# A change to a kernel

A Trainium2 kernel in raw Bass. Each change is traced through the code before it is run; then its result is given, and at the end why.

## The inputs

From the reference program:

~~~python
kernel_name = 'mk_adj_resnorm_d1_adj_r2_7f86a3'
~~~

The reference program's inputs, by name, type and shape:

~~~text
x: float32 [4096, 128]
adj: float32 [4096, 4096]
L0_gnn_gat_W: float32 [3, 128, 128]
L0_gnn_gat_a: float32 [3, 256, 1]
L0_gnn_edge_Wih: float32 [384, 128]
L0_gnn_edge_Whh: float32 [384, 128]
L0_gnn_edge_bih: float32 [384]
L0_gnn_edge_bhh: float32 [384]
L0_gnn_node_Wih: float32 [384, 128]
L0_gnn_node_Whh: float32 [384, 128]
L0_gnn_node_bih: float32 [384]
L0_gnn_node_bhh: float32 [384]
~~~

## The kernel

This version passes the check below. Parts that the changes do not touch are left out, as marked.

~~~python
import itertools
import numpy as np
from contextlib import ExitStack
import concourse.bass as bass
import concourse.mybir as mybir
P = 128
N = 4096
T = N // P
HEADS = 3
G3 = 3 * P
ALPHA = 0.2
NEG_INF = -9.0e15
EPS = 1e-5
KC = 9
SLOTS = 4 * KC
RND = 5
SEG = N // 4
CAND = 32
GT = 4
NG = T // GT
CH = GT * KC
Q = 32
GP = GT * P
ROW = P + 4
# ... lines 25 to 29 left out
ALU = mybir.AluOpType
ACT = mybir.ActivationFunctionType
AX = mybir.AxisListType
def build(nc, d, out):
    ctx = ExitStack()
    with ctx:
        def sb(name, shape, dt=fp32):
            return ctx.enter_context(nc.sbuf_tensor(name, shape, dt))
        def pb(name, shape, dt=fp32):
            return ctx.enter_context(nc.psum_tensor(name, shape, dt))
        def sem(name):
            return ctx.enter_context(nc.semaphore(name))
        e_dram = nc.dram_tensor("e_rows", (2 * HEADS, N), fp32, kind="Internal").ap()
        table = nc.dram_tensor("table", (N + 1, ROW), fp32, kind="Internal").ap()
        TX = sb("TX", [P, T, ROW])
        X = TX[:, :, 0:P]
        ST = sb("ST", [P, N])
        NST = sb("NST", [P, N])
        E6 = sb("E6", [P, T, 2 * HEADS])
        diag = sb("diag", [P, T])
        W = sb("W", [P, HEADS, P])
        WT = sb("WT", [P, HEADS, P])
        a12 = sb("a12", [P, 2 * HEADS])
        U = sb("U", [P, 4 * HEADS])
# ... lines 54 to 66 left out
        AV = sb("AV", [P, NG, SLOTS])
        MB = sb("MB", [P, NG, 4, SLOTS])
        IDX = sb("IDX", [P, NG, CH])
        TG = sb("TG", [P, NG, CH])
# ... lines 71 to 76 left out
        V = sb("V", [P, GT, CAND])
        I = sb("I", [P, GT, CAND], u32)
        K = sb("K", [P, GT * CAND])
        K0 = sb("K0", [P, GT * CAND])
        Ks = sb("Ks", [P, GT * CAND], u32)
        KK = sb("KK", [P, 2, GT * CAND], u32)
        QK = sb("QK", [P, 2, 2, 4, CAND])
        S = sb("S", [P, 2, 8 * RND])
        Ku = sb("Ku", [P, 2, SLOTS], u32)
        F = sb("F", [P, 4, SLOTS])
        MH = sb("MH", [P, 4, SLOTS])
        QF = sb("QF", [P, 3, GT, KC])
        HS = sb("HS", [P, 2, P])
        EQ = sb("EQ", [P, HEADS, SLOTS])
        ER = sb("ER", [P, 4 * HEADS, SLOTS])
        sm = sb("sm", [P, 3, 4 * HEADS])
        MN = sb("MN", [P, 4, SLOTS])
        WH = sb("WH", [P, HEADS, SLOTS])
        WQ = sb("WQ", [P, GT, KC, HEADS])
# ... lines 96 to 99 left out
        def tick_cell():
            n = next(cells)
            return tick[:, n:n + 1]
        arena = sb("arena", [P, 7 * N + 256])
        def at(start, size):
            assert start + size <= 7 * N + 256
            return arena[:, start:start + size]
        A = [at(r * N, N) for r in range(4)]
# ... lines 108 to 117 left out
        NS = at(at4, HEADS * GP).rearrange("p (h i) -> p h i", h=HEADS)
        SN = at(at4 + HEADS * GP, GP)
        SC1 = [NST[:, k * GP:(k + 1) * GP] for k in range(6)]
        SC2 = [at(at4 + (HEADS + 1 + k) * GP, GP) for k in range(6)]
# ... lines 122 to 126 left out
        gH2 = sb("gH2", [P, 2 * HEADS])
        xg = [sb(f"xg{i}", [P, GP]) for i in range(2)]
        at5 = at4 + (HEADS + 7) * GP
        gs = at(at5, GP)
        yc, *yo = (at(at5 + k * GP, GP).rearrange("p (t f) -> p t f", f=P) for k in (1, 2, 3))
        st6 = sb("st6", [P, GT, 6])
        mv = sb("mv", [P, GT, 2])
        rstd = sb("rstd", [P, GT])
        GR = pb("GR", [P, 4, GP])
        B = [pb(f"B{i}", [P, 4 * P]) for i in range(4)] + [GR[:, 0, :]]
        s_load = sem("s_load")
        s_c = sem("s_c")
        s_cb = sem("s_cb")
        s_u = sem("s_u")
        s_ue = sem("s_ue")
        block = ctx.enter_context(nc.Block())
        g = {k: sem("g_" + k) for k in (
            "ld", "at", "off", "off2", "pm", "mm", "ev", "e", "ed", "eg", "a", "aoff", "ep", "att", "mx",
            "ex", "w", "tr", "cp", "num", "nev", "sup", "sev", "chain")}
        fe, fn, gf = ({k: sem(pre + k) for k in ("gates", "tanh", "pre", "n", "new", "chain")} for pre in ("fe_", "fn_", "gf_"))
        y, gy = ({k: sem(pre + k) for k in ("sum", "tr", "y", "sq", "norm", "out", "chain")} for pre in ("y_", "gy_"))
        s_wsum, s_sn, s_oh2, s_d2a = map(sem, ("s_wsum", "s_sn", "s_oh2", "s_d2a"))
        a_in = [sem(f"a_in{r}") for r in range(4)]
        h_in = [sem(f"h_in{r}") for r in range(2)]
        h2_in = [sem(f"h2_in{r}") for r in range(2)]
        s_max, s_scan, s_chk, s_sel, s_idx, s_mm, s_hev, s_e, s_score, s_zero, s_tab, s_ok, s_okm, s_flag = map(sem, (
            "s_max", "s_scan", "s_chk", "s_sel", "s_idx", "s_mm", "s_hev", "s_e", "s_score", "s_zero", "s_tab", "s_ok", "s_okm", "s_flag"))
        s_half = sem("s_half")
        x_in = [sem(f"x_in{i}") for i in range(2)]
        gx_in = sem("gx_in")
        s_oh = sem("s_oh")
        s_d1 = sem("s_d1")
        s_carry = sem("s_carry")
        s_pool = sem("s_pool")
        s_pidx, s_soft, s_ex, s_d2, s_num, s_ns, s_sup = map(sem, (
            "s_pidx", "s_soft", "s_ex", "s_d2", "s_num", "s_ns", "s_sup"))
        LOADS = 16 * 14
        def arrived_x(eng, n, par):
            eng.wait_ge(x_in[par], (n - par) * 8 + 16)
        def arrived(eng, G, par):
            eng.wait_ge(h2_in[par], (G - par) * (8 * CH) + 16 * CH)
        def gates(pe, s, n, k, src, x):
            pe.wait_ge(s["pre"], n + 1)
            for b in range(2):
                nc.tensor.matmul(GR[:, b, :], Wi[:, k, b * P:(b + 1) * P], src, start=True, stop=False)
                nc.tensor.matmul(GR[:, b, :], Wh[:, k, b * P:(b + 1) * P], x, start=False, stop=True)
            nc.tensor.matmul(GR[:, 2, :], Wi[:, k, 2 * P:], src, start=True, stop=True)
            nc.tensor.matmul(GR[:, 3, :], Wh[:, k, 2 * P:], x, start=True, stop=True).then_inc(s["gates"], 1)
        def gates_act(act, s, n, k, sc, for_pool=False):
            act.wait_ge(s["gates"], n + 1)
            act.wait_ge(s["new"], n + 1)
            nc.scalar.activation(sc[0], GR[:, 0, :], ACT.Tanh, scale=0.5, bias=gb[:, k, 0:1])
            last = nc.scalar.activation(sc[1], GR[:, 1, :], ACT.Tanh, scale=0.5, bias=gb[:, k, 1:2])
            if for_pool:
                last.then_inc(s["chain"], 1)
                act.wait_ge(s["chain"], n + 1)
                nc.scalar.activation(sc[1], sc[1], ACT.Identity, scale=0.5, bias=half[:, 0:1])
                nc.scalar.activation(sc[3], GR[:, 2, :], ACT.Identity, bias=gb[:, k, 2:3])
            nc.scalar.activation(sc[2], GR[:, 3, :], ACT.Identity, scale=0.5, bias=gb[:, k, 3:4]).then_inc(s["tanh"], 1)
        def cand_act(act, s, n, k, sc, for_pool=False):
            act.wait_ge(s["pre"], n + 2)
            if for_pool:
                nc.scalar.activation(sc[5], sc[4], ACT.Tanh).then_inc(s["n"], 1)
            else:
                nc.scalar.activation(sc[5], sc[4], ACT.Tanh, bias=gb[:, k, 2:3]).then_inc(s["n"], 1)
        def cand_dve(dve, s, n, sc):
            dve.wait_ge(s["tanh"], n + 1)
            nc.vector.scalar_tensor_tensor(sc[4], sc[0], 1.0, sc[2], ALU.add, ALU.mult).then_inc(s["chain"], 1)
            dve.wait_ge(s["chain"], 3 * n + 1)
            nc.vector.tensor_tensor(sc[4], sc[4], GR[:, 2, :], ALU.add).then_inc(s["pre"], 1)
        def new_dve(dve, s, n, sc, x, dest):
            dve.wait_ge(s["n"], n + 1)
            nc.vector.tensor_tensor(sc[4], x, sc[5], ALU.subtract).then_inc(s["chain"], 1)
            dve.wait_ge(s["chain"], 3 * n + 2)
            nc.vector.scalar_tensor_tensor(sc[4], sc[1], 1.0, sc[4], ALU.add, ALU.mult).then_inc(s["chain"], 1)
            dve.wait_ge(s["chain"], 3 * n + 3)
            nc.vector.scalar_tensor_tensor(dest, sc[4], 0.5, sc[5], ALU.mult, ALU.add).then_inc(s["new"], 1)
        def sum_dve(dve, s, n, G, node, made):
            dve.wait_ge(*made)
            nc.vector.tensor_tensor(gs, node, ST[:, bass.ds(G * GP, GP)], ALU.add).then_inc(s["sum"], 1)
        def back_pe(pe, s, n):
            pe.wait_ge(s["sum"], n + 1)
            pe.wait_ge(s["y"], n + 1)
            for r in range(GT):
                last = nc.tensor.transpose(B[3][:, r * P:(r + 1) * P], gs[:, r * P:(r + 1) * P], ident[:, :])
            last.then_inc(s["tr"], 1)
        def y_dve(dve, s, n, G):
            dve.wait_ge(s["tr"], n + 1)
            dve.wait_ge(s["norm"], n + 1)
            for r in range(GT):
                last = nc.vector.scalar_tensor_tensor(yc[:, r, :], B[3][:, r * P:(r + 1) * P], diag[:, bass.ds(G * GT + r, 1)],
                                                      TX[:, bass.ds(G * GT + r, 1), 0:P].rearrange("p a f -> p (a f)"), ALU.mult, ALU.add)
            last.then_inc(s["chain"], 1)
            dve.wait_ge(s["chain"], 3 * n + 1)
            nc.vector.memset(tick_cell(), 0.0)
            for r in range(GT):
                last = nc.vector.bn_stats(st6[:, r, :], yc[:, r, :])
            last.then_inc(s["chain"], 1)
            dve.wait_ge(s["chain"], 3 * n + 2)
            nc.vector.memset(tick_cell(), 0.0)
            for r in range(GT):
                last = nc.vector.bn_aggr(mv[:, r, :], st6[:, r, :])
            last.then_inc(s["y"], 1)
        def dev_act(act, s, n):
            act.wait_ge(s["y"], n + 2)
            nc.scalar.activation(rstd[:, :], mv[:, :, 1], ACT.Sqrt, bias=eps[:, 0:1]).then_inc(s["sq"], 1)
        def norm_dve(dve, s, n, par):
            dve.wait_ge(s["sq"], n + 1)
            nc.vector.reciprocal(rstd[:, :], rstd[:, :]).then_inc(s["chain"], 1)
            dve.wait_ge(s["chain"], 3 * n + 3)
            dve.wait_ge(s["out"], 16 * n + 16)
            for r in range(GT):
                last = nc.vector.tensor_scalar(yo[par][:, r, :], yc[:, r, :], mv[:, r, 0:1], rstd[:, r:r + 1], ALU.subtract, ALU.mult)
            last.then_inc(s["norm"], 1)
        def store(sp, s, n, par):
            sp.wait_ge(s["norm"], n + 2)
            sp.dma_start(out.rearrange("(t p) f -> p t f", p=P)[:, bass.ds(n * GT, GT), :], yo[par]).then_inc(s["out"], 16)
        def rest(eng, run):
            eng.wait_ge(s_flag, 1)
            with eng.If(eng.value_load(flag[0:1, 0:1], min_val=0, max_val=1) > 0):
                run()
        @block.sync
        def _(sp):
            with nc.allow_non_contiguous_dma(reason="small"):
                sp.dma_start(TX[:, :, 0:P], d["x1"][1:N + 1, :].rearrange("(t p) f -> p t f", p=P)).then_inc(s_load, 16)
                sp.dma_start(iota[:, :], d["iota"]).then_inc(s_load, 16)
# ... lines 253 to 264 left out
            def load_adj(G):
                for r in range(GT):
                    t = G * GT + r
                    sp.wait_ge(s_scan, t + 1)
                    sp.wait_ge(s_chk, t + 1)
                    sp.dma_start(A[r], d["adj"][bass.ds(t * P, P), :]).then_inc(a_in[r], 16)
            def load_x(G, par, done):
                sp.wait_ge(done, G + 1)
                sp.dma_start(xg[par][:, :], d["xT"][:, bass.ds(G * GP, GP)]).then_inc(x_in[par], 16)
            load_adj(0)
            with sp.Fori(0, NG // 2 - 1) as it:
                for u in range(2):
                    load_adj(it * 2 + 1 + u)
                    load_x(it * 2 + u, u, fe["new"])
            load_adj(NG - 1)
            load_x(NG - 2, 0, fe["new"])
            load_x(NG - 1, 1, fe["new"])
            sp.wait_ge(s_zero, 1)
            sp.dma_start(table[0:1, :], zrow[0:1, :]).then_inc(s_tab, 16)
            sp.wait_ge(s_score, 1)
            for k in range(4):
                sp.dma_start(table[1 + k * 8 * P:1 + (k + 1) * 8 * P, :].rearrange("(t p) f -> p t f", p=P), TX[:, k * 8:(k + 1) * 8, :]).then_inc(s_tab, 16)
            sp.wait_ge(fe["new"], NG + 2)
            load_x(0, 0, fn["new"])
            with sp.Fori(0, NG // 2 - 1) as it:
                for u in range(2):
                    load_x(it * 2 + 1 + u, 1 - u, fn["new"])
                    store(sp, y, it * 2 + u, u)
            load_x(NG - 1, 1, fn["new"])
            store(sp, y, NG - 2, 0)
            store(sp, y, NG - 1, 1)
            sp.wait_ge(y["out"], 16 * (NG + 2))
            def general():
                sp.dma_start(off, d["off"]).then_inc(g["ld"], 16)
                adjT = d["adjT"].rearrange("(j p) i -> p j i", p=P)
                with sp.Fori(0, T) as t:
                    sp.wait_ge(g["mm"], t + 1)
                    sp.dma_start(gA[:, :].rearrange("p (j i) -> p j i", i=P), adjT[:, :, bass.ds(t * P, P)]).then_inc(g["at"], 16)
                sp.wait_ge(g["ed"], T + 1)
                with nc.allow_non_contiguous_dma(reason="the scores as rows"):
                    for k in range(2 * HEADS):
                        sp.dma_start(e_dram[k, :].rearrange("(t p) -> p t", p=P), E6[:, :, k]).then_inc(g["eg"], 16)
                sp.wait_ge(g["eg"], 16 * 2 * HEADS)
                with sp.Fori(0, T) as t:
                    sp.wait_ge(g["w"], t * HEADS + 1)
                    sp.dma_start(gA[:, :], d["adj"][bass.ds(t * P, P), :]).then_inc(g["a"], 16)
                    for h in range(HEADS):
                        sp.wait_ge(g["att"], t * HEADS + h + 1)
                        sp.dma_start(gEp[:, :], e_dram[h:h + 1, :].to_broadcast([P, N])).then_inc(g["ep"], 16)
                        sp.dma_start(gEm[:, :], e_dram[HEADS + h:HEADS + h + 1, :].to_broadcast([P, N])).then_inc(g["ep"], 16)
                with sp.Fori(0, NG) as G:
                    sp.wait_ge(gf["new"], G * 2 + 1)
                    sp.dma_start(xg[0][:, :], d["xT"][:, bass.ds(G * GP, GP)]).then_inc(gx_in, 16)
                    store(sp, gy, G, 0)
                sp.wait_ge(gy["out"], 16 * (NG + 1))
            rest(sp, general)
        @block.gpsimd
        def _(pool):
            nc.gpsimd.memset(ones[:, :], 1.0).then_inc(s_c, 1)
            nc.gpsimd.memset(eps[:, :], EPS).then_inc(s_c, 1)
            nc.gpsimd.memset(half[:, :], 0.5).then_inc(s_c, 1)
            pool.sem_inc(fe["pre"], 1)
            pool.sem_inc(fe["new"], 2)
            nc.gpsimd.memset(TX[:, :, P:], 0.0).then_inc(s_c, 1)
            nc.gpsimd.memset(ptick[:, :], 0.0).then_inc(s_carry, 1)
# ... lines 330 to 332 left out
            def carry(n):
                pool.wait_ge(s_carry, n + 1)
                nc.gpsimd.tensor_tensor(ptick[0:1, 1:2], ptick[0:1, 0:1], ptick[0:1, 0:1], ALU.add).then_inc(s_carry, 1)
            def tt(o, a, b, op, s):
                return nc.gpsimd.tensor_tensor(o, a, b, op).then_inc(s, 1)
            def cand_pool(n):
                pool.wait_ge(fe["tanh"], n + 1)
                tt(SC1[4], SC1[0], SC1[2], ALU.mult, s_pool)
                pool.wait_ge(s_pool, n * 4 + 1)
                tt(SC1[4], SC1[4], SC1[2], ALU.add, s_pool)
                pool.wait_ge(s_pool, n * 4 + 2)
                tt(SC1[4], SC1[4], SC1[3], ALU.add, fe["pre"])
            def new_pool(n, par):
                pool.wait_ge(fe["n"], n + 1)
                tt(SC1[4], xg[par][:, :], SC1[5], ALU.subtract, s_pool)
                pool.wait_ge(s_pool, n * 4 + 3)
                tt(SC1[4], SC1[4], SC1[1], ALU.mult, s_pool)
                pool.wait_ge(s_pool, n * 4 + 4)
                tt(ST[:, bass.ds(n * GP, GP)], SC1[4], SC1[5], ALU.add, fe["new"])
# ... lines 352 to 371 left out
            pool.wait_ge(s_mm, T + 8)
            with pool.Fori(0, NG // 2) as it:
                for par in range(2):
                    pool.wait_ge(s_num, it * 2 * GT + par * GT + 4)
# ... lines 376 to 379 left out
                    for n in range(CH):
                        pool.indirect_dma_start(HG2[par][:, n, :], None, table, bass.IndirectOffsetOnAxis(idx[par][:, n:n + 1], axis=0),
                                                bounds_check=last_row, oob_is_err=False).then_inc(h2_in[par], 16)
        @block.vector
        def _(dve):
            dve.sem_inc(g["w"], 1)
            dve.sem_inc(g["att"], 1)
            for s in (y, gy):
                dve.sem_inc(s["y"], 1)
                dve.sem_inc(s["norm"], 1)
            for s in (fn, gf):
                dve.sem_inc(s["pre"], 1)
            dve.sem_inc(fn["new"], 2)
            dve.sem_inc(gf["new"], 1)
            dve.sem_inc(y["out"], 32)
            dve.sem_inc(gy["out"], 16)
            dve.sem_inc(s_scan, 4)
            dve.sem_inc(g["ed"], 1)
            dve.wait_ge(s_load, LOADS)
            for k in range(2):
                nc.vector.tensor_tensor(gb[:, k, 0:2], bT[:, 2 * k, 0:2], bT[:, 2 * k + 1, 0:2], ALU.add).then_inc(s_cb, 1)
                nc.vector.tensor_copy(gb[:, k, 2:3], bT[:, 2 * k, 2:3]).then_inc(s_cb, 1)
                nc.vector.tensor_scalar(gb[:, k, 3:4], bT[:, 2 * k + 1, 2:3], 0.5, None, ALU.mult).then_inc(s_cb, 1)
            dve.wait_ge(s_cb, 6)
            nc.vector.tensor_scalar(gb[:, :, 0:2], gb[:, :, 0:2], 0.5, None, ALU.mult).then_inc(s_cb, 1)
            dve.wait_ge(s_u, 1)
            for k, o in ((0, 0), (3, 3), (6, 3), (9, 0)):
                last = nc.vector.tensor_copy(U[:, k:k + 3], B[2][:, o:o + 3])
            last.then_inc(s_ue, 1)
            def chain(sem, base):
                count = [0]
                def done(ins, wait=True):
                    ins.then_inc(sem, 1)
                    count[0] += 1
                    if wait:
                        dve.wait_ge(sem, base + count[0])
                return done, count
            def carry():
                nc.vector.memset(tick_cell(), 0.0)
            SEL = 65
            def select(it, par):
                G = it * 2 + par
# ... lines 422 to 432 left out
                KF = KK[:, :, :].bitcast(fp32)
# ... lines 434 to 498 left out
            dve.wait_ge(s_chk, T + 4)
            done, count = chain(s_ok, 0)
            done(nc.vector.tensor_reduce(chk[:, 0:1], MB[:, :, :, :].rearrange("p a b s -> p (a b s)"), AX.X, ALU.add), False)
            done(nc.vector.tensor_scalar(E6[:, :, 0], diag[:, :], 0.0, None, ALU.is_gt))
            done(nc.vector.tensor_tensor(E6[:, :, 1], sgn[:, :, 0], E6[:, :, 0], ALU.subtract))
            done(nc.vector.tensor_reduce(chk[:, 1:2], E6[:, :, 1], AX.X, ALU.add), False)
            done(nc.vector.tensor_reduce(chk[:, 3:4], sgn[:, :, 1], AX.X, ALU.add))
            nc.vector.tensor_tensor(chk[:, 2:3], chk[:, 1:2], chk[:, 0:1], ALU.subtract).then_inc(s_okm, 1)
            dve.wait_ge(s_okm, 2)
            done(nc.vector.tensor_scalar(chk[0:1, 4:5], B[3][0:1, 0:1], 0.0, None, ALU.not_equal))
            nc.vector.scalar_tensor_tensor(flag[0:1, 0:1], B[3][0:1, 1:2], 0.0, chk[0:1, 4:5], ALU.not_equal, ALU.max).then_inc(s_flag, 1)
            dve.wait_ge(s_e, T)
            EB = B[2][:, 0:T * HEADS].rearrange("p (t h) -> p t h", h=HEADS)
            done(nc.vector.tensor_scalar(E6[:, :, 0:HEADS], EB, ALPHA, None, ALU.mult))
            nc.vector.tensor_tensor(TX[:, :, P:P + HEADS], E6[:, :, 0:HEADS], EB, ALU.max).then_inc(s_score, 1)
            dve.wait_ge(s_score, 1)
            SOFT = 43
            def softmax(G, par):
                done, count = chain(s_soft, G * SOFT)
                arrived(dve, G, par)
                H = HG2[par].rearrange("p (t k) f -> p t k f", k=KC)
                B4 = lambda x: x[:, :, :].rearrange("p (b h) s -> p b h s", h=HEADS)
                for q in range(4):
                    for t in range(GT):
                        o = EQ[Q * t:Q * (t + 1), :, :].rearrange("p h (k q) -> p k h q", q=4)[:, :, :, q]
                        done(nc.vector.tensor_copy(o, H[Q * q:Q * (q + 1), t, :, P:P + HEADS]), q == 3 and t == GT - 1)
                mb = MB[:, bass.ds(G, 1), :, :].rearrange("p a b s -> p (a b) s")
                each_head = lambda x: x.unsqueeze(2).to_broadcast([P, 4, HEADS, SLOTS])
                each_row = lambda x: x.unsqueeze(1).to_broadcast([P, 4, HEADS, SLOTS])
                done(nc.vector.tensor_scalar(MN[:, :, :], mb, 1.0, -NEG_INF, ALU.subtract, ALU.mult), False)
                done(nc.vector.tensor_tensor(B4(ER), each_row(EQ[:, :, :]), each_head(mb), ALU.mult))
                done(nc.vector.tensor_tensor(B4(ER), B4(ER), each_head(MN[:, :, :]), ALU.add))
                done(nc.vector.tensor_reduce(sm[:, 0, :], ER[:, :, :], AX.X, ALU.max))
                nc.vector.tensor_tensor(ER[:, :, :], ER[:, :, :], sm[:, 0, :].unsqueeze(2).to_broadcast([P, 4 * HEADS, SLOTS]), ALU.subtract).then_inc(s_ex, 1)
                done(nc.vector.tensor_copy(tgt[:, :], TG[:, bass.ds(G, 1), :].rearrange("p a c -> p (a c)")), False)
                dve.wait_ge(s_ex, 2 * G + 2)
                done(nc.vector.tensor_reduce(sm[:, 1, :], ER[:, :, :], AX.X, ALU.add))
                done(nc.vector.tensor_tensor(B4(ER), B4(ER), each_head(mb), ALU.mult), False)
                done(nc.vector.reciprocal(sm[:, 2, :], sm[:, 1, :]))
                done(nc.vector.tensor_tensor(ER[:, :, :], ER[:, :, :], sm[:, 2, :].unsqueeze(2).to_broadcast([P, 4 * HEADS, SLOTS]), ALU.mult))
                done(nc.vector.tensor_reduce(WH[:, :, :], B4(ER).rearrange("p b h s -> p h s b"), AX.X, ALU.add))
                av = AV[:, bass.ds(G, 1), :].to_broadcast([P, HEADS, SLOTS])
                done(nc.vector.tensor_tensor(WH[:, :, :], WH[:, :, :], av, ALU.mult))
                for q in range(4):
                    for t in range(GT):
                        i_ = WH[Q * t:Q * (t + 1), :, :].rearrange("p h (k q) -> p k h q", q=4)[:, :, :, q]
                        done(nc.vector.tensor_copy(WQ[Q * q:Q * (q + 1), t, :, :], i_), q == 3 and t == GT - 1)
                assert count[0] == SOFT, count[0]
            def spread(t, r):
                dve.wait_ge(s_num, t + 7)
                of = tgt[:, r * KC:(r + 1) * KC].unsqueeze(2).to_broadcast([P, KC, P])
                nc.vector.tensor_tensor(OH2[r % 2], iota[:, :].unsqueeze(1).to_broadcast([P, KC, P]), of, ALU.is_equal).then_inc(s_oh2, 1)
                dve.wait_ge(s_oh2, t + 1)
                nc.vector.tensor_tensor(D2[r % 2][:, :, 0, :], OH2[r % 2], WQ[:, r, :, 0:1].to_broadcast([P, KC, P]), ALU.mult).then_inc(s_d2, 1)
            def step(G, par, last):
                m = G - 1
                softmax(G, par)
                if last:
                    cand_dve(dve, fn, m, SC2)
                spread(G * GT, 0)
                if last:
                    new_dve(dve, fn, m, SC2, xg[1 - par][:, :], gs)
                    sum_dve(dve, y, m, m, gs, (fn["new"], m + 3))
                spread(G * GT + 1, 1)
                spread(G * GT + 2, 2)
                if last:
                    y_dve(dve, y, m, m)
                spread(G * GT + 3, 3)
                if last:
                    norm_dve(dve, y, m, 1 - par)
            dve.wait_ge(fe["new"], NG + 2)
            step(0, 0, False)
            with dve.Fori(0, NG // 2 - 1) as it:
                step(it * 2 + 1, 1, True)
                step(it * 2 + 2, 0, True)
            step(NG - 1, 1, True)
            cand_dve(dve, fn, NG - 1, SC2)
            new_dve(dve, fn, NG - 1, SC2, xg[1][:, :], gs)
            sum_dve(dve, y, NG - 1, NG - 1, gs, (fn["new"], NG + 2))
            y_dve(dve, y, NG - 1, NG - 1)
            norm_dve(dve, y, NG - 1, 1)
            def general():
                dve.wait_ge(y["out"], 16 * (NG + 2))
                dve.wait_ge(g["ld"], 16)
                with dve.Fori(0, T) as t:
                    dve.wait_ge(g["at"], 16 * (t + 1))
                    blk = gA[:, bass.ds(t * P, P)]
                    nc.vector.tensor_tensor(blk, blk, off, ALU.mult).then_inc(g["off"], 1)
                    dve.wait_ge(g["off"], t + 1)
                    nc.vector.tensor_scalar(gB[:, :], gA[:, :], 0.0, None, ALU.is_gt)
                    nc.vector.tensor_scalar(gC[:, :], gA[:, :], 0.0, None, ALU.is_lt).then_inc(g["pm"], 1)
                    dve.wait_ge(g["e"], t + 1)
                    nc.vector.tensor_scalar(gH2[:, :], B[4][:, 0:6], ALPHA, None, ALU.mult).then_inc(g["off2"], 1)
                    dve.wait_ge(g["off2"], t + 1)
                    nc.vector.tensor_tensor(E6[:, bass.ds(t, 1), :].rearrange("p a f -> p (a f)"), B[4][:, 0:6], gH2[:, :], ALU.max).then_inc(g["ed"], 1)
                with dve.Fori(0, T) as t:
                    dve.wait_ge(g["a"], 16 * (t + 1))
                    blk = gA[:, bass.ds(t * P, P)]
                    nc.vector.tensor_tensor(blk, blk, off, ALU.mult).then_inc(g["aoff"], 1)
                    dve.wait_ge(g["aoff"], t + 1)
                    for h in range(HEADS):
                        i = t * HEADS + h
                        c = [0]
                        def link(ins):
                            ins.then_inc(g["chain"], 1)
                            c[0] += 1
                            dve.wait_ge(g["chain"], i * 5 + c[0])
                        dve.wait_ge(g["ep"], 32 * (i + 1))
                        dve.wait_ge(g["tr"], 8 * i + 1)
                        link(nc.vector.scalar_tensor_tensor(gB[:, :], gA[:, :], 0.0, gEp[:, :], ALU.is_gt, ALU.mult))
                        link(nc.vector.scalar_tensor_tensor(gC[:, :], gA[:, :], 0.0, gEm[:, :], ALU.is_lt, ALU.mult))
                        nc.vector.tensor_tensor(gB[:, :], gB[:, :], gC[:, :], ALU.add).then_inc(g["att"], 1)
                        dve.wait_ge(g["att"], i + 2)
                        link(nc.vector.tensor_scalar(gC[:, :], gA[:, :], 0.0, NEG_INF, ALU.is_equal, ALU.mult))
                        link(nc.vector.tensor_tensor(gB[:, :], gB[:, :], gC[:, :], ALU.add))
                        nc.vector.tensor_reduce(gmx[:, 1:2], gB[:, :], AX.X, ALU.max, negate=True).then_inc(g["mx"], 1)
                        dve.wait_ge(g["ex"], i + 1)
                        link(nc.vector.reciprocal(gmx[:, 3:4], gmx[:, 2:3]))
                        nc.vector.scalar_tensor_tensor(gB[:, :], gB[:, :], gmx[:, 3:4], gA[:, :], ALU.mult, ALU.mult).then_inc(g["w"], 1)
                with dve.Fori(0, NG) as G:
                    cand_dve(dve, gf, G * 2, SC2)
                    dve.wait_ge(gx_in, 16 * (G + 1))
                    new_dve(dve, gf, G * 2, SC2, xg[0][:, :], ST[:, bass.ds(G * GP, GP)])
                    cand_dve(dve, gf, G * 2 + 1, SC2)
                    new_dve(dve, gf, G * 2 + 1, SC2, xg[0][:, :], gs)
                    sum_dve(dve, gy, G, G, gs, (gf["new"], G * 2 + 3))
                    y_dve(dve, gy, G, G)
                    norm_dve(dve, gy, G, 0)
            rest(dve, general)
        @block.scalar
        def _(act):
            act.sem_inc(g["ev"], 1)
            act.sem_inc(g["cp"], 1)
            act.sem_inc(g["nev"], 1)
            act.sem_inc(g["sev"], 1)
            act.sem_inc(s_chk, 4)
            act.sem_inc(s_hev, 2)
            act.sem_inc(s_ns, 2)
            def count_signs(t, r):
                act.wait_ge(s_chk, t + 4)
                nc.scalar.activation(junk, A[r], ACT.Sign, accum_out=sgn[:, bass.ds(t, 1), 0:1].rearrange("p a b -> p (a b)")).then_inc(s_half, 1)
                act.wait_ge(s_half, t + 1)
                nc.scalar.activation(junk, A[r], ACT.Relu, scale=-1.0, accum_out=sgn[:, bass.ds(t, 1), 1:2].rearrange("p a b -> p (a b)")).then_inc(s_chk, 1)
            def weigh(G, par):
                for r in range(GT):
                    act.wait_ge(s_oh, G * GT + r + 1)
                    for c in range(KC):
                        last = nc.scalar.activation(D1[r][:, c, 0, :], D1[r][:, c, 1, :], ACT.Copy, scale=vQ[par][:, r * KC + c:r * KC + c + 1])
                    last.then_inc(s_d1, 1)
            def evict(t, r):
                act.wait_ge(s_mm, t + 9)
                nc.scalar.activation(ST[:, bass.ds(t * P, P)], B[r % 2][:, 0:P], ACT.Copy)
                nc.scalar.activation(HS[:, r % 2, :], B[r % 2][:, P:2 * P], ACT.Copy).then_inc(s_hev, 1)
            def step1(G, par, edge, ahead):
                weigh(G, par)
                if edge:
                    gates_act(act, fe, G - 1, 0, SC1, True)
                for r in range(GT):
                    t = G * GT + r
                    if ahead:
                        act.wait_ge(a_in[r], 16 * (G + 2))
                        count_signs(t + GT, r)
                    evict(t, r)
                    if edge and r == 0:
                        cand_act(act, fe, G - 1, 0, SC1, True)
            for r in range(GT):
                act.wait_ge(a_in[r], 16)
# ... lines 666 to 668 left out
            step1(0, 0, False, True)
            with act.Fori(0, NG // 2 - 1) as it:
                step1(it * 2 + 1, 1, True, True)
                step1(it * 2 + 2, 0, True, True)
            step1(NG - 1, 1, True, False)
            gates_act(act, fe, NG - 1, 0, SC1, True)
            cand_act(act, fe, NG - 1, 0, SC1, True)
            def spread(t, r):
                act.wait_ge(s_oh2, t + 1)
                for c in range(KC):
                    for h in range(1, HEADS):
                        last = nc.scalar.activation(D2[r % 2][:, c, h, :], OH2[r % 2][:, c, :], ACT.Copy, scale=WQ[:, r, c, h:h + 1])
                last.then_inc(s_d2a, 1)
            def evict2(t, r):
                act.wait_ge(s_num, t + 9)
                nc.scalar.activation(NS[:, :, r * P:(r + 1) * P], B[r % 2][:, 0:G3].rearrange("p (h i) -> p h i", h=HEADS), ACT.Copy).then_inc(s_ns, 1)
            def mean_heads(G):
                act.wait_ge(s_wsum, G + 1)
                nc.scalar.activation(SN, B[2][:, :], ACT.Copy, scale=1.0 / HEADS).then_inc(s_sn, 1)
            def step2(G, last):
                m = G - 1
                if last:
                    mean_heads(m)
                act.wait_ge(s_ex, 2 * G + 1)
                nc.scalar.activation(ER[:, :, :], ER[:, :, :], ACT.Exp).then_inc(s_ex, 1)
                if last:
                    gates_act(act, fn, m, 1, SC2)
                t = G * GT
                spread(t, 0)
                if last:
                    cand_act(act, fn, m, 1, SC2)
                spread(t + 1, 1)
                evict2(t, 0)
                spread(t + 2, 2)
                evict2(t + 1, 1)
                if last:
                    dev_act(act, y, m)
                spread(t + 3, 3)
                evict2(t + 2, 2)
                evict2(t + 3, 3)
            step2(0, False)
            with act.Fori(0, NG // 2 - 1) as it:
                step2(it * 2 + 1, True)
                step2(it * 2 + 2, True)
            step2(NG - 1, True)
            mean_heads(NG - 1)
            gates_act(act, fn, NG - 1, 1, SC2)
            cand_act(act, fn, NG - 1, 1, SC2)
            dev_act(act, y, NG - 1)
            def general():
                with act.Fori(0, T) as t:
                    act.wait_ge(g["mm"], t + 2)
                    nc.scalar.activation(ST[:, bass.ds(t * P, P)], B[0][:, 0:P], ACT.Copy)
                    nc.scalar.activation(gH[:, :], B[0][:, P:G3], ACT.Copy).then_inc(g["ev"], 1)
                with act.Fori(0, T) as t:
                    for h in range(HEADS):
                        i = t * HEADS + h
                        act.wait_ge(g["mx"], i + 1)
                        nc.scalar.activation(gB[:, :], gB[:, :], ACT.Exp, bias=gmx[:, 1:2], accum_out=gmx[:, 2:3]).then_inc(g["ex"], 1)
                        for q in range(8):
                            act.wait_ge(g["tr"], 8 * i + q + 2)
                            nc.scalar.activation(gW[:, q * 512:(q + 1) * 512], B[q % 2][:, :], ACT.Copy).then_inc(g["cp"], 1)
                        act.wait_ge(g["num"], i + 1)
                        nc.scalar.activation(gN[:, h, :], B[2][:, 0:P], ACT.Copy).then_inc(g["nev"], 1)
                    act.wait_ge(g["sup"], t + 1)
                    nc.scalar.activation(NST[:, bass.ds(t * P, P)], B[3][:, 0:P], ACT.Copy, scale=1.0 / HEADS).then_inc(g["sev"], 1)
                with act.Fori(0, NG) as G:
                    for k in range(2):
                        gates_act(act, gf, G * 2 + k, k, SC2)
                        cand_act(act, gf, G * 2 + k, k, SC2)
                    dev_act(act, gy, G)
            rest(act, general)
        @block.tensor
        def _(pe):
# ... lines 743 to 745 left out
            pe.sem_inc(g["tr"], 1)
# ... lines 747 to 753 left out
            def edge_gates(G, par):
                pe.wait_ge(s_hev, G * GT + GT + 2)
                arrived_x(pe, G, par)
                gates(pe, fe, G, 0, ST[:, bass.ds(G * GP, GP)], xg[par][:, :])
# ... lines 758 to 770 left out
            sums(0, 0, False)
            with pe.Fori(0, NG // 2 - 1) as it:
                sums(it * 2 + 1, 1, True)
                sums(it * 2 + 2, 0, True)
# ... lines 775 to 778 left out
            def heads(t, r, rows):
                pe.wait_ge(s_d2, t + 1)
                pe.wait_ge(s_d2a, t + 1)
                pe.wait_ge(s_ns, t + 1)
                for c in range(KC):
                    last = nc.tensor.matmul(B[r % 2][:, 0:G3], rows(r, c), D2[r % 2][:, c, :, :].rearrange("p h i -> p (h i)"), start=(c == 0), stop=(c == KC - 1))
                last.then_inc(s_num, 1)
            def node(G, par):
                pe.wait_ge(s_ns, G * GT + GT + 2)
                for h in range(HEADS):
                    last = nc.tensor.matmul(B[2][:, :], W[:, h, :], NS[:, h, :], start=(h == 0), stop=(h == HEADS - 1))
                last.then_inc(s_wsum, 1)
                pe.wait_ge(s_sn, G + 1)
                arrived_x(pe, G + NG, par)
                gates(pe, fn, G, 1, SN, xg[par][:, :])
            def step(G, par, last):
                if last:
                    node(G - 1, 1 - par)
                rows = lambda r, c: HG2[par][:, r * KC + c, 0:P]
                t = G * GT
                heads(t, 0, rows)
                heads(t + 1, 1, rows)
                if last:
                    back_pe(pe, y, G - 1)
                heads(t + 2, 2, rows)
                heads(t + 3, 3, rows)
            pe.wait_ge(s_score, 1)
            pe.wait_ge(fe["pre"], NG + 1)
            step(0, 0, False)
            with pe.Fori(0, NG // 2 - 1) as it:
                step(it * 2 + 1, 1, True)
                step(it * 2 + 2, 0, True)
            step(NG - 1, 1, True)
            node(NG - 1, 1)
            back_pe(pe, y, NG - 1)
            def general():
                pe.wait_ge(g["ld"], 16)
                with pe.Fori(0, T) as t:
                    pe.wait_ge(g["pm"], t + 1)
                    pe.wait_ge(g["ev"], t + 1)
                    for k, src in enumerate((gA, gB, gC)):
                        for j in range(T):
                            last = nc.tensor.matmul(B[0][:, k * P:(k + 1) * P], X[:, j, :], src[:, j * P:(j + 1) * P], start=(j == 0), stop=(j == T - 1))
                    last.then_inc(g["mm"], 1)
                    pe.wait_ge(g["ev"], t + 2)
                    pe.wait_ge(g["ed"], t + 1)
                    nc.tensor.matmul(B[4][:, 0:6], gH[:, 0:P], U[:, 0:6], start=True, stop=False)
                    nc.tensor.matmul(B[4][:, 0:6], gH[:, P:], U[:, 6:12], start=False, stop=True).then_inc(g["e"], 1)
                with pe.Fori(0, T) as t:
                    for h in range(HEADS):
                        i = t * HEADS + h
                        pe.wait_ge(g["w"], i + 2)
                        for q in range(8):
                            if q < 2:
                                pe.wait_ge(g["cp"], 8 * i + 1)
                            else:
                                pe.wait_ge(g["cp"], 8 * i + q)
                            for j in range(4):
                                last = nc.tensor.transpose(B[q % 2][:, j * P:(j + 1) * P], gB[:, (4 * q + j) * P:(4 * q + j + 1) * P], ident[:, :])
                            last.then_inc(g["tr"], 1)
                        pe.wait_ge(g["cp"], 8 * i + 8 + 1)
                        pe.wait_ge(g["nev"], i + 1)
                        for j in range(T):
                            last = nc.tensor.matmul(B[2][:, 0:P], X[:, j, :], gW[:, j * P:(j + 1) * P], start=(j == 0), stop=(j == T - 1))
                        last.then_inc(g["num"], 1)
                    pe.wait_ge(g["nev"], (t + 1) * HEADS + 1)
                    pe.wait_ge(g["sev"], t + 1)
                    for h in range(HEADS):
                        last = nc.tensor.matmul(B[3][:, 0:P], W[:, h, :], gN[:, h, :], start=(h == 0), stop=(h == HEADS - 1))
                    last.then_inc(g["sup"], 1)
                with pe.Fori(0, NG) as G:
                    pe.wait_ge(g["sev"], T + 1)
                    pe.wait_ge(gx_in, 16 * (G + 1))
                    for k, src in enumerate((ST, NST)):
                        gates(pe, gf, G * 2 + k, k, src[:, bass.ds(G * GP, GP)], xg[0][:, :])
                    back_pe(pe, gy, G)
            rest(pe, general)
def kernel(x, adj, L0_gnn_gat_W, L0_gnn_gat_a, L0_gnn_edge_Wih, L0_gnn_edge_Whh, L0_gnn_edge_bih, L0_gnn_edge_bhh,
# ... lines 857 to 864 left out
    arrays = {
# ... lines 866 to 872 left out
        "iota": np.tile(np.arange(P, dtype=np.float32), (P, 1)),
        "rq": quad % Q,
        "bounds": np.tile(np.stack([np.arange(4), np.arange(1, 5)]).astype(np.float32) * N, (P, 1, 1)),
        "seg1": np.tile(np.repeat(np.arange(4, dtype=np.float32) * SEG + 1, 8), (P, GT)) + quad // Q * N,
# ... lines 877 to 879 left out
    d = {k: nc.dram_tensor("in_" + k, v.shape, mybir.dt.from_np(v.dtype), kind="ExternalInput").ap() for k, v in arrays.items()}
    out = nc.dram_tensor("out", (N, P), fp32, kind="ExternalOutput").ap()
# ... lines 882 to 885 left out
~~~

## The check

Each version is built for the chip and then run in the instruction-level simulator with its race detector on. The run must end, and the outputs must be finite and agree with the reference within bounds. A version can fail by a data race, a semaphore race, a deadlock, NaN or inf, wrong values, a read of memory that it has not written, or a refusal by the build. The simulator fills memory that was never written with NaN and refuses most reads of bytes that still belong to an earlier tile.

## Change 1, to the kernel above

~~~diff
--- before.py
+++ after.py
@@ -286,11 +286,11 @@
                 sp.dma_start(table[1 + k * 8 * P:1 + (k + 1) * 8 * P, :].rearrange("(t p) f -> p t f", p=P), TX[:, k * 8:(k + 1) * 8, :]).then_inc(s_tab, 16)
             sp.wait_ge(fe["new"], NG + 2)
             load_x(0, 0, fn["new"])
-            with sp.Fori(0, NG // 2 - 1) as it:
+            load_x(1, 1, fn["new"])
+            with sp.Fori(1, NG // 2) as it:
                 for u in range(2):
-                    load_x(it * 2 + 1 + u, 1 - u, fn["new"])
-                    store(sp, y, it * 2 + u, u)
-            load_x(NG - 1, 1, fn["new"])
+                    load_x(it * 2 + u, u, fn["new"])
+                    store(sp, y, it * 2 + u - 2, u)
             store(sp, y, NG - 2, 0)
             store(sp, y, NG - 1, 1)
             sp.wait_ge(y["out"], 16 * (NG + 2))
@@ -513,7 +513,7 @@
             nc.vector.tensor_tensor(TX[:, :, P:P + HEADS], E6[:, :, 0:HEADS], EB, ALU.max).then_inc(s_score, 1)
             dve.wait_ge(s_score, 1)
             SOFT = 43
-            def softmax(G, par):
+            def softmax(G, par, between):
                 done, count = chain(s_soft, G * SOFT)
                 arrived(dve, G, par)
                 H = HG2[par].rearrange("p (t k) f -> p t k f", k=KC)
@@ -531,6 +531,7 @@
                 done(nc.vector.tensor_reduce(sm[:, 0, :], ER[:, :, :], AX.X, ALU.max))
                 nc.vector.tensor_tensor(ER[:, :, :], ER[:, :, :], sm[:, 0, :].unsqueeze(2).to_broadcast([P, 4 * HEADS, SLOTS]), ALU.subtract).then_inc(s_ex, 1)
                 done(nc.vector.tensor_copy(tgt[:, :], TG[:, bass.ds(G, 1), :].rearrange("p a c -> p (a c)")), False)
+                between()
                 dve.wait_ge(s_ex, 2 * G + 2)
                 done(nc.vector.tensor_reduce(sm[:, 1, :], ER[:, :, :], AX.X, ALU.add))
                 done(nc.vector.tensor_tensor(B4(ER), B4(ER), each_head(mb), ALU.mult), False)
@@ -550,33 +551,32 @@
                 nc.vector.tensor_tensor(OH2[r % 2], iota[:, :].unsqueeze(1).to_broadcast([P, KC, P]), of, ALU.is_equal).then_inc(s_oh2, 1)
                 dve.wait_ge(s_oh2, t + 1)
                 nc.vector.tensor_tensor(D2[r % 2][:, :, 0, :], OH2[r % 2], WQ[:, r, :, 0:1].to_broadcast([P, KC, P]), ALU.mult).then_inc(s_d2, 1)
-            def step(G, par, last):
-                m = G - 1
-                softmax(G, par)
-                if last:
-                    cand_dve(dve, fn, m, SC2)
+            def finish(m, par):
+                y_dve(dve, y, m, m)
+                norm_dve(dve, y, m, par)
+            def new_and_sum(m, par):
+                new_dve(dve, fn, m, SC2, xg[par][:, :], gs)
+                sum_dve(dve, y, m, m, gs, (fn["new"], m + 3))
+            def step(G, par, node, done):
+                softmax(G, par, lambda: finish(G - 2, par) if done else None)
                 spread(G * GT, 0)
-                if last:
-                    new_dve(dve, fn, m, SC2, xg[1 - par][:, :], gs)
-                    sum_dve(dve, y, m, m, gs, (fn["new"], m + 3))
                 spread(G * GT + 1, 1)
                 spread(G * GT + 2, 2)
-                if last:
-                    y_dve(dve, y, m, m)
+                if node:
+                    cand_dve(dve, fn, G - 1, SC2)
                 spread(G * GT + 3, 3)
-                if last:
-                    norm_dve(dve, y, m, 1 - par)
+                if node:
+                    new_and_sum(G - 1, 1 - par)
             dve.wait_ge(fe["new"], NG + 2)
-            step(0, 0, False)
-            with dve.Fori(0, NG // 2 - 1) as it:
-                step(it * 2 + 1, 1, True)
-                step(it * 2 + 2, 0, True)
-            step(NG - 1, 1, True)
+            step(0, 0, False, False)
+            step(1, 1, True, False)
+            with dve.Fori(1, NG // 2) as it:
+                step(it * 2, 0, True, True)
+                step(it * 2 + 1, 1, True, True)
+            finish(NG - 2, 0)
             cand_dve(dve, fn, NG - 1, SC2)
-            new_dve(dve, fn, NG - 1, SC2, xg[1][:, :], gs)
-            sum_dve(dve, y, NG - 1, NG - 1, gs, (fn["new"], NG + 2))
-            y_dve(dve, y, NG - 1, NG - 1)
-            norm_dve(dve, y, NG - 1, 1)
+            new_and_sum(NG - 1, 1)
+            finish(NG - 1, 1)
             def general():
                 dve.wait_ge(y["out"], 16 * (NG + 2))
                 dve.wait_ge(g["ld"], 16)
@@ -685,33 +685,36 @@
             def mean_heads(G):
                 act.wait_ge(s_wsum, G + 1)
                 nc.scalar.activation(SN, B[2][:, :], ACT.Copy, scale=1.0 / HEADS).then_inc(s_sn, 1)
-            def step2(G, last):
+            def step2(G, node, done):
                 m = G - 1
-                if last:
-                    mean_heads(m)
+                t = G * GT
                 act.wait_ge(s_ex, 2 * G + 1)
                 nc.scalar.activation(ER[:, :, :], ER[:, :, :], ACT.Exp).then_inc(s_ex, 1)
-                if last:
-                    gates_act(act, fn, m, 1, SC2)
-                t = G * GT
+                if node:
+                    evict2(t - 1, 3)
+                if done:
+                    dev_act(act, y, G - 2)
                 spread(t, 0)
-                if last:
-                    cand_act(act, fn, m, 1, SC2)
+                if node:
+                    mean_heads(m)
                 spread(t + 1, 1)
                 evict2(t, 0)
                 spread(t + 2, 2)
+                if node:
+                    gates_act(act, fn, m, 1, SC2)
                 evict2(t + 1, 1)
-                if last:
-                    dev_act(act, y, m)
                 spread(t + 3, 3)
+                if node:
+                    cand_act(act, fn, m, 1, SC2)
                 evict2(t + 2, 2)
-                evict2(t + 3, 3)
-            step2(0, False)
-            with act.Fori(0, NG // 2 - 1) as it:
-                step2(it * 2 + 1, True)
-                step2(it * 2 + 2, True)
-            step2(NG - 1, True)
+            step2(0, False, False)
+            step2(1, True, False)
+            with act.Fori(1, NG // 2) as it:
+                step2(it * 2, True, True)
+                step2(it * 2 + 1, True, True)
+            evict2(T - 1, 3)
             mean_heads(NG - 1)
+            dev_act(act, y, NG - 2)
             gates_act(act, fn, NG - 1, 1, SC2)
             cand_act(act, fn, NG - 1, 1, SC2)
             dev_act(act, y, NG - 1)
@@ -783,25 +786,28 @@
                 for c in range(KC):
                     last = nc.tensor.matmul(B[r % 2][:, 0:G3], rows(r, c), D2[r % 2][:, c, :, :].rearrange("p h i -> p (h i)"), start=(c == 0), stop=(c == KC - 1))
                 last.then_inc(s_num, 1)
-            def node(G, par):
+            def times_w(G):
                 pe.wait_ge(s_ns, G * GT + GT + 2)
                 for h in range(HEADS):
                     last = nc.tensor.matmul(B[2][:, :], W[:, h, :], NS[:, h, :], start=(h == 0), stop=(h == HEADS - 1))
                 last.then_inc(s_wsum, 1)
+            def node_gates(G, par):
                 pe.wait_ge(s_sn, G + 1)
                 arrived_x(pe, G + NG, par)
                 gates(pe, fn, G, 1, SN, xg[par][:, :])
-            def step(G, par, last):
-                if last:
-                    node(G - 1, 1 - par)
+            def step(G, par, node):
                 rows = lambda r, c: HG2[par][:, r * KC + c, 0:P]
                 t = G * GT
                 heads(t, 0, rows)
+                if node:
+                    times_w(G - 1)
                 heads(t + 1, 1, rows)
-                if last:
-                    back_pe(pe, y, G - 1)
+                if node:
+                    node_gates(G - 1, 1 - par)
                 heads(t + 2, 2, rows)
                 heads(t + 3, 3, rows)
+                if node:
+                    back_pe(pe, y, G - 1)
             pe.wait_ge(s_score, 1)
             pe.wait_ge(fe["pre"], NG + 1)
             step(0, 0, False)
@@ -809,7 +815,8 @@
                 step(it * 2 + 1, 1, True)
                 step(it * 2 + 2, 0, True)
             step(NG - 1, 1, True)
-            node(NG - 1, 1)
+            times_w(NG - 1)
+            node_gates(NG - 1, 1)
             back_pe(pe, y, NG - 1)
             def general():
                 pe.wait_ge(g["ld"], 16)
~~~

### Trace

1. Hunks in order.
   - SP: `load_x(1, 1, ...)` is hoisted, the loop becomes `Fori(1, NG // 2)`, and stores lag by two groups (`xg`, `x_in`, `yo`, `y["out"]`).
   - DVE softmax: a `between()` callback is placed before the `s_ex` wait.
   - DVE step: `finish` (y and norm) of group G-2 runs in that callback. `cand_dve` follows spread 2 and new/sum follows spread 3 (`SC2`, `gs`, `yc`, `rstd`, `B[3]`, GR bank 2).
   - ACT: Exp comes first, then the late `evict2(t - 1, 3)`, `dev_act(G - 2)`, and `mean_heads`, `gates_act` and `cand_act` spread through the step (`NS`, `SN`, `B[1]`, `B[2]`).
   - PE: `node` is split into `times_w` and `node_gates`, and `back_pe` moves to the end of the step.

2. Trip counts. NG=8, T=32. DVE and ACT run steps 0, 1, then it=1..3 giving 2..7. PE still runs 0, then 1..6, then 7. `finish` covers 0..5 in steps 2..7, then 6 and 7 after them. SP issues x 0,1, then (x2, store0, x3, store1), (x4, store2, x5, store3), (x6, store4, x7, store5), store6, store7. All eight are covered. Parities: `finish(G - 2, par)` and `xg[1 - par]` for G-1 both match. The lowest index, it*2+u-2, is 0 at it=1.

3. Are the tick cells exhausted? `tick_cell()` is called while the code is traced. Earlier, outside the general path, `y_dve` was traced twice in the loop, once in the last step and once after it, four times. Now `finish` is traced twice in the loop and twice after. The count is equal, so the unseen length of `tick` is not stressed.

4. Is `NS` overwritten before `times_w` reads it? `evict2(t)` leaves `s_ns` = t+3, starting from 2. `times_w(G-1)` waits for 4G+2, which is exactly `evict2(4G-1,3)`, now in ACT step G. The next writer is `evict2(t, 0)`, after `mean_heads(m)` on ACT, which waits `s_wsum` >= m+1. That increment sits on the last `times_w` matmul. Closed for all G; at the end `evict2(31,3)` makes 34, and `times_w(7)` waits for 34.

5. Banks 0 and 1: `heads(t,0)` needs `s_ns` >= 4G+1, so `evict2(4G-2)` is done. `heads(t+1,1)` needs 4G+2, the late eviction. `heads(t+2)` needs 4G+3 and `heads(t+3)` needs 4G+4, both from evictions in the same step. Each bank is evicted before it is rewritten.

6. Bank 2 and `SN`: `times_w(m)` follows `node_gates(m-1)`, which waited `s_sn` >= m, so the ACT read of `B[2]` is over. `mean_heads(m)` overwrites `SN` after `s_wsum`; the Trainium skill's TensorE page says matmuls complete in program order, so `gates(m-1)` has finished with `SN`. For m=0, PE waited `s_score`, behind the DVE reads of the scores.

7. GR banks: `gates(n)` waits `fn["pre"]` >= n+1. The start value is 1 and `cand_dve(n-1)` raises it to n+1, after `tanh` closed the ACT reads. At n=0, `pe.wait_ge(fe["pre"], NG + 1)` covers the first pass.

8. `gates_act(m)` rewrites `SC2[1]`. Does `fn["new"]` >= m+1 protect it? No: from 2, `new_dve(m-1)` leaves m+2, so this wait only proves m-2. In step G, however, ACT already waited `s_ex` >= 2G+1, issued by DVE in softmax(G), after `sum_dve(m-1)` waited for `new` = m+2. At the tail no Exp comes between: `new_dve(6)` against `gates_act(7)`. There `dev_act(act, y, NG - 2)` stands first and waits y >= 8, raised by `y_dve(6)` after `sum_dve(6)` waited `new` = 9. Closed. `SC2[4]` and `SC2[5]` are covered by the same order plus `n` and `pre`.

9. `gs`: `new_dve(m)` overwrites what `back_pe(m-1)` reads. For m=1, step 2 runs `finish(0)` first, whose `y_dve` waits `tr` >= 1. For m=6, `finish(5)` in step 7 waits `tr` >= 6. For m=7, `finish(6)` stands before it and waits `tr` >= 7. Closed.

10. `B[3]`, `yc`, `mv`, `rstd`: `back_pe(n)` waits y >= n+1, so `y_dve(n-1)` has read `B[3]`. `y_dve(n)` waits `norm` >= n+1, so `yc` and `mv` are free, and `dev_act(n)` waits y >= n+2, behind it. The chain counts 3n+1, 3n+2, 3n+3 stay contiguous because `finish` runs whole. `fn["chain"]` likewise gets one from cand and two from new, in order.

11. Does the callback disturb softmax? It touches neither `s_soft` nor `ER`, `EQ`, `MN`, `tgt`. The name `done` in `step` is a bool, while softmax has its own local. SOFT stays 43. `WQ` is rewritten only after `s_ex` = 2G+2, and Exp(G) follows all scaling copies of the prior step in the strict FIFO ACT queue.

12. `xg`: `load_x(n)` waits `fn["new"]` >= n+1, meaning `new_dve(n-2)` is done, which lies behind `gates(n-2)`. x0 and x1 are admitted by the starting 2, and SP first waits `fe["new"]` >= NG+2, so the first pass has released both buffers. `x_in` is one semaphore per parity with one load in flight.

13. `yo`: `norm_dve(n)` waits `out` >= 16n+16 from 32; n=2 needs 48, store 0. Stores n-2 and n-1 share the semaphore, and the Trainium skill's DMA page warns that a later DMA's increments can fill an earlier count. Can store n-1 be in flight at that wait? It is issued after `norm(n-1)`, one whole step earlier in the middle trips. At the tail, store 6 can be in flight when `norm_dve(7)` waits 128, while store 5 was issued a step-7 body earlier. The distances are the old ones: norm(6) and norm(7) were already separated only by the tail. A small residual risk remains.

14. Deadlock walk, step G.
    - DVE subtracts; ACT does Exp and `evict2(t-1)`, then `dev_act` needs `y_dve(G-2)`, which needs `back_pe(G-2)` at the end of PE step G-1. That needs `sum(G-2)`, already issued by DVE.
    - DVE norm takes `sq`, then spread 0, then `heads(t)`, `times_w`, `mean_heads`, `heads(t+1)` and `node_gates`.
    - DVE spread 2 needs `heads(t)`. ACT does spread 1, evict 0, spread 2 and `gates_act`; then `cand_dve` proceeds.
    - DVE spread 3 needs `heads(t+1)`. ACT does evict 1, spread 3 and `cand_act`; `new_dve`, sum and `back_pe` follow.

    No edge points back. SP: store 0 needs norm(0) in step 2, x3 needs new(1) at its end, store 1 needs norm(1) in step 3. x4 needs new(2), used in step 5. Tail: `mean_heads(7)`, `dev_act(6)` and `gates_act(7)` all have their producers earlier on DVE and PE.

15. Pool: the refill of `HG2` waits `s_num` 4G+4, i.e. `heads(4G-5)`, the last reader of that parity. `times_w` and `back_pe` add no `s_num`. The general path's DVE wait of 160 equals 32+8*16.

16. No fault was found. The riskiest new access is `gates_act(7)` over `SC2[1]`, closed by `dev_act(act, y, NG - 2)` before it; next is the late `evict2(t - 1, 3)`, closed by the `s_ns` and `s_wsum` waits. The forecast is a pass, with the shared `out` semaphore as the remaining doubt.

Verdict before the run: it passes the check (chance of passing: 91 in 100).

### Result

The version failed with a semaphore race.

~~~text
SemaphoreRace: DVE (I-1691) waits for semaphore $152 y_out >= 48, which can be met by SP (I-247) (incremented it to 48) and also by SP (I-265) (incremented it to 64): on hardware the wait may pass after either.
~~~

## Trying a fix

Step 13 weighs this semaphore but wrongly lets distance in time stand for order. `y["out"]` starts at 32. The DVE wait for 48 is `norm_dve(2)`; store 0 raises the count to 48, store 1 to 64. Store 1 follows only `norm_dve(1)`, so it comes neither after that wait nor after store 0 has landed. Before the change, `load_x(n)` was queued after store n-2, and `norm_dve(n)` lies behind that load's arrival; this likely supplied the order. The new loop puts `load_x(it * 2 + u, ...)` before `store(sp, y, it * 2 + u - 2, u)`. A repair must order each store's increment after the previous ones. A wait on SP before every `y` store does so and keeps the early loads. The `gy` stores already alternate with `norm_dve`.

~~~diff
--- before.py
+++ after.py
@@ -291,6 +291,9 @@
                 for u in range(2):
                     load_x(it * 2 + u, u, fn["new"])
+                    sp.wait_ge(y["out"], 16 * (it * 2 + u))
                     store(sp, y, it * 2 + u - 2, u)
+            sp.wait_ge(y["out"], 16 * NG)
             store(sp, y, NG - 2, 0)
+            sp.wait_ge(y["out"], 16 * (NG + 1))
             store(sp, y, NG - 1, 1)
             sp.wait_ge(y["out"], 16 * (NG + 2))
~~~

Store n now waits for 16n+32, the initial 32 plus n landed stores. Store 1 therefore increments after store 0, and the same holds through stores 6 and 7. No cycle arises: each wait needs only earlier SP stores, and their norms precede the later work on DVE. The final count stays 160. The remaining risk is another ordering fault that this first message hid; the buffer and semaphore walks show none. Chance of passing: 88 in 100.

The patched version passed the check.

The pass confirms that ordering each `y` store after the ones before it removes the race; it does not prove which order protected the old kernel, and the patched version was not run on a chip. The patch cures the fault with more order than needed: stores to `yo[0]` and `yo[1]` can no longer overlap. One semaphore per `yo` buffer would also do, so "A repair must order each store's increment after the previous ones" is too strict. "each wait needs only earlier SP stores" is false: all count the 32 from DVE.

## Why change 1 failed

An increment that a wait does not count is safe when ordered after the wait or after the increments counted; it can race when ordered after neither, as here. The likely old protection rests on the Trainium skill's DMA page: an increment lands after every earlier write of its engine, and both transfers cover 128 partitions, hence 16 engines. A full x2 count therefore proved store 0. On a chip, eight engines finished with both stores also add 16, and the DVE could then overwrite `yo[0]` while store 0 reads it; this was not run.

The trace in hindsight. Step 13 went wrong. It stated the hazard and the page's warning, then set it aside with "one whole step earlier in the middle trips" and "The distances are the old ones". The place of the loads among the stores had changed. Listing SP's issues old against new would have shown it. For n=2 the step should have asked which wait reaching the DVE proves store 0 complete, what keeps store 1 unissued until the wait has passed, or what puts its increment after store 0's; nothing in the failing version does. The patched version supplies the last.

Step 13 also placed the residual risk at the tail, while the reported wait is in a middle trip. Step 2 wrote out the new SP order but did not compare it with the old one. Step 16 repeated the doubt yet forecast a pass. The counts in steps 4, 5, 8 and 15 stand on recount. The run of the patched version showed no second fault.

To carry over. When a change reorders DMAs on one queue or delays a wait on a semaphore shared by two buffers' stores, name for each wait the line that proves the intended DMA complete, keeps the next one unissued until the wait has passed, or puts its increment after the counted ones; distance in steps proves none of these.
